# A change to a kernel

A Trainium2 kernel in raw Bass. Each change is traced through the code before it is run; then its result is given, and at the end why.

## The inputs

From the reference program:

~~~python
kernel_name = 'mk_conv_seq_d1_conv_nchw256_r2_e01132'
_drawn_inputs = setup_inputs
def setup_inputs(seed: int=0):
    np.random.seed(seed)
    _w = jnp.asarray
    def _rec_inputs():
        import jax
        import jax.numpy as jnp
        _gk = jax.random.key(seed)
        x = 7.22e-05 + 1 * jax.random.normal(jax.random.fold_in(_gk, 1), (8, 128, 32, 32), jnp.float32)
        return x
    x = _rec_inputs()
    def _L0_conv_setup():
        import jax, jax.numpy as jnp
        import numpy as np
        B, C, CI, H, W = (8, 128, 64, 32, 32)
        key = jax.random.key(seed)
        ks = jax.random.split(key, 8)
        s = 0.05
        return {'x': jax.random.normal(ks[0], (B, C, H, W), dtype=jnp.float32), 'Wq': jax.random.normal(ks[1], (CI, C), dtype=jnp.float32) * s, 'bq': jax.random.normal(ks[2], (CI,), dtype=jnp.float32) * s, 'Wk': jax.random.normal(ks[3], (CI, C), dtype=jnp.float32) * s, 'bk': jax.random.normal(ks[4], (CI,), dtype=jnp.float32) * s, 'Wv': jax.random.normal(ks[5], (C, C), dtype=jnp.float32) * s, 'bv': jax.random.normal(ks[6], (C,), dtype=jnp.float32) * s, 'gamma': jnp.zeros((1,), dtype=jnp.float32) + 0.5}
    _L0_conv_all = _L0_conv_setup()
    _L0_conv_in = {k: v for k, v in _L0_conv_all.items() if k in ('Wq', 'bq', 'Wk', 'bk', 'Wv', 'bv', 'gamma')}
    del _L0_conv_all
    return {'x': x, 'L0_conv_Wq': _L0_conv_in['Wq'], 'L0_conv_bq': _L0_conv_in['bq'], 'L0_conv_Wk': _L0_conv_in['Wk'], 'L0_conv_bk': _L0_conv_in['bk'], 'L0_conv_Wv': _L0_conv_in['Wv'], 'L0_conv_bv': _L0_conv_in['bv'], 'L0_conv_gamma': _L0_conv_in['gamma']}
def setup_inputs(seed=0):
    import zlib
    import numpy as np
    out = dict(_drawn_inputs(seed))
    spreads = {}
    factors = {'L0_conv_bq': 4.162, 'L0_conv_bk': 8.0}
    for name, (base, spread) in spreads.items():
        noise = np.random.default_rng([zlib.crc32(name.encode()), seed]).standard_normal(out[name].shape)
        drawn = base * np.exp(spread * noise) if base else spread * noise
        out[name] = jnp.asarray(drawn.astype(out[name].dtype))
    for name, factor in factors.items():
        out[name] = (out[name] * factor).astype(out[name].dtype)
    return out
~~~

## The kernel

This version passes the check below. Parts that the changes do not touch are left out, as marked.

~~~python
from collections import namedtuple
from contextlib import ExitStack
import concourse.bass as bass
import concourse.mybir as mybir
BATCHES = 8
CHANNELS = 128
HEAD = 64
PIXELS = 32 * 32
TILE = 128
CHUNK = 512
CHUNKS = PIXELS // CHUNK
TILES = PIXELS // TILE
CHUNK_TILES = CHUNK // TILE
STEPS = CHUNKS * TILES
AHEAD = 2
HALVES = 2
HALF_TILES = CHUNK_TILES // HALVES
RING = 4
# ... lines 19 to 25 stand in the diff
    2: (["mx6a"], ["mx6b"]),
    3: (["mx7a", "mx7b"], []),
    4: ([], ["qk_next"]),
    5: (["mt1"], []),
    6: (["v0_next"], []),
    7: (["out_prev"], []),
    8: ([], []),
    9: (["mx0a_next"], ["mx0b_next"]),
    10: (["mx1a_next"], ["mx1b_next"]),
    11: (["mx2a_next"], ["mx2b_next"]),
    12: (["mx3a_next", "mx3b_next"], []),
    13: ([], ["mt0_next"]),
# ... lines 38 to 47 stand in the diff
def bank_order(bank, jobs):
    return [j for j in jobs if bank in banks_of(j)]
Batch = namedtuple("Batch", "pair parity")
def index(b):
    return 2 * b.pair + b.parity
def after(b):
    return Batch(b.pair, 1) if b.parity == 0 else Batch(b.pair + 1, 0)
def before(b):
    return Batch(b.pair, 0) if b.parity == 1 else Batch(b.pair - 1, 1)
def over_batches(engine, batch_body):
    batch_body(Batch(0, 0), False, True)
    with engine.Fori(0, BATCHES // 2 - 1) as pair:
        batch_body(Batch(pair, 1), True, True)
        batch_body(Batch(pair + 1, 0), True, True)
    batch_body(Batch(BATCHES // 2 - 1, 1), True, False)
def lo_count(b, k):
    mine = [i for i in range(STEPS) if (i in POOL_STEPS) == (k in POOL_STEPS)]
    return len(mine) * index(b) + mine.index(k) + 1
def mx_count(b, job):
    return 2 * TILES * index(b) + 2 * int(job[2]) + "ab".index(job[3]) + 1
def jobs_of(step, has_prev, has_next):
    return [[j for j in jobs if (has_prev or j != "out_prev") and (has_next or not j.endswith("_next"))]
            for jobs in JOBS[step]]
def all_jobs(has_prev, has_next):
    return [j for step in range(STEPS) for jobs in jobs_of(step, has_prev, has_next) for j in jobs]
def wait(engine, semaphore, count):
    if isinstance(count, int) and count <= 0:
# ... lines 75 to 91 stand in the diff
    bf16 = mybir.dt.bfloat16
    ALU = mybir.AluOpType
    ACT = mybir.ActivationFunctionType
    AX = mybir.AxisListType
    x_dram = x.rearrange("b c h w -> b c (h w)")
    out_dram = out.rearrange("b c h w -> b c (h w)")
    with ExitStack() as ctx:
        def sbuf(name, shape, dtype):
            return ctx.enter_context(nc.sbuf_tensor(name, shape, dtype))
        def psum(name, shape, dtype):
            return ctx.enter_context(nc.psum_tensor(name, shape, dtype))
        def sem(name):
            return ctx.enter_context(nc.semaphore(name))
        identity = sbuf("identity", [128, 128], fp32)
        identity_r = sbuf("identity_r", [128, 128], fp32r)
        w_qk = sbuf("w_qk", [2 * HEAD, CHANNELS], fp32)
# ... lines 108 to 114 stand in the diff
        x_sb = sbuf("x_sb", [CHANNELS, 2, PIXELS], fp32)
        x_bias = sbuf("x_bias", [CHANNELS, 2, PIXELS], fp32)
        v_full = sbuf("v_full", [TILE, 2, CHUNK_TILES, CHANNELS], fp32)
        qk_hi = sbuf("qk_hi", [2 * HEAD, PIXELS], fp32r)
        qk_lo = sbuf("qk_lo", [2 * HEAD, PIXELS], fp32r)
        q_hihi = [sbuf(f"q_hihi{p}", [128, PIXELS], fp32r) for p in range(2)]
        k_hilo = [sbuf(f"k_hilo{p}", [128, PIXELS], fp32r) for p in range(2)]
        q_lomax = [sbuf(f"q_lomax{p}", [128, PIXELS], fp32r) for p in range(2)]
        k_hione = [sbuf(f"k_hione{p}", [128, PIXELS], fp32r) for p in range(2)]
        values = [sbuf(f"values{p}", [TILE, TILES, VCOLS], fp32r) for p in range(2)]
        values_b = [sbuf(f"values_b{p}", [TILE, TILES, CHANNELS + 2], bf16) for p in range(2)]
        neg_max = sbuf("neg_max", [TILE, 2, TILES], fp32)
        neg_max_r = sbuf("neg_max_r", [TILE, TILES], fp32r)
        weight = sbuf("weight", [TILE, RING, CHUNK], fp32)
        weight_hi = sbuf("weight_hi", [TILE, RING, CHUNK], fp32r)
        weight_lo = sbuf("weight_lo", [TILE, RING, CHUNK], bf16)
        low_sum = sbuf("low_sum", [TILE, CHUNK_TILES, CHANNELS], fp32)
        total = sbuf("total", [TILE, CHUNK_TILES, CHANNELS], fp32)
        one_over = sbuf("one_over", [TILE, CHUNK_TILES], fp32)
        scaled = sbuf("scaled", [TILE, CHUNK_TILES, CHANNELS], fp32)
        y_sb = sbuf("y_sb", [CHANNELS, CHUNKS, CHUNK], fp32)
# ... lines 136 to 142 stand in the diff
        y_stored = [sem(f"y_stored{h}") for h in range(CHUNKS)]
        pool_setup = sem("pool_setup")
        x_bias_done = sem("x_bias_done")
        v_hi_done = sem("v_hi_done")
        v_lo_done = sem("v_lo_done")
        values_b_done = sem("values_b_done")
# ... lines 149 to 154 stand in the diff
        mt_done = sem("mt_done")
        scores_done = sem("scores_done")
# ... lines 157 to 168 stand in the diff
        weight_lo_done = sem("weight_lo_done")
        sums_freed = sem("sums_freed")
        y_done = sem("y_done")
        block = ctx.enter_context(nc.Block())
        def bank(i):
            return work[:, i * CHUNK:(i + 1) * CHUNK]
        def chunk(h):
# ... lines 176 to 181 stand in the diff
                n = index(b)
                return dram[n] if isinstance(n, int) else dram[bass.ds(sp.snap(n), 1)].rearrange("b c n -> (b c) n")
            def x_of(b):
                return image(x_dram, b)
            def load_x(b, source):
# ... lines 187 to 197 stand in the diff
            def store_y(b, h):
                place = image(out_dram, b)
                sp.wait_ge(y_done, CHUNKS * index(b) + h + 1)
                sp.dma_start(place[:, chunk(h)], y_sb[:, h]).then_inc(y_stored[h], 16)
            def batch(b, has_prev, has_next, load):
                if load:
                    source = x_of(after(after(b)))
                    sp.wait_ge(v_lo_done, CHUNKS * index(b) + CHUNKS)
                    load_x(after(after(b)), source)
                if has_next:
                    spread(after(b))
# ... lines 209 to 221 stand in the diff
                batch(Batch(pair + 1, 0), True, True, True)
            batch(Batch(2, 1), True, True, True)
            batch(Batch(3, 0), True, True, False)
            batch(Batch(3, 1), True, False, False)
            store_y(Batch(3, 1), 1)
            for h in range(CHUNKS):
                sp.wait_ge(y_stored[h], 16 * BATCHES)
        @block.gpsimd
        def _(pool):
            pool.memset(identity[:, :], 0.0).then_inc(pool_setup, 1)
            pool.wait_ge(pool_setup, 1)
            pool.affine_select(out=identity[:, :], in_=identity[:, :], compare_op=ALU.not_equal, fill=1.0,
                               base=0, pattern=[[-1, 128]], channel_multiplier=1).then_inc(pool_setup, 1)
            pool.wait_ge(pool_setup, IDENTITY_MADE)
            pool.tensor_scalar(identity_r[:, :], identity[:, :], 0.0, 1.0, ALU.add, ALU.mult).then_inc(pool_setup, 1)
            made = IDENTITY_MADE + 1
            for p in range(2):
                pool.wait_ge(pool_setup, made)
                pool.memset(values[p][:, :, 2 * CHANNELS:VCOLS].bitcast(fp32), 1.0).then_inc(pool_setup, 1)
                pool.memset(values_b[p][:, :, CHANNELS:CHANNELS + 2], 1.0).then_inc(pool_setup, 1)
                pool.wait_ge(pool_setup, made + 2)
                pool.memset(q_lomax[p][HEAD:128, :].bitcast(fp32), 0.0).then_inc(pool_setup, 1)
                pool.memset(k_hione[p][HEAD:128, :].bitcast(fp32), 0.0).then_inc(pool_setup, 1)
                pool.wait_ge(pool_setup, made + 4)
# ... lines 246 to 256 stand in the diff
            def split_values(b, half):
                tiles = slice(half * CHUNK_TILES, (half + 1) * CHUNK_TILES)
                c = CHUNKS * index(b) + half
                pool.wait_ge(v_full_done, c + 1)
                wait(pool, sums_step, STEPS * (index(b) - 1))
                pool.tensor_scalar(values[b.parity][:, tiles, CHANNELS:2 * CHANNELS], v_full[:, half], 0.0, 1.0,
                                   ALU.add, ALU.mult).then_inc(v_hi_done, 1)
                pool.tensor_scalar(values_b[b.parity][:, tiles, 0:CHANNELS], v_full[:, half], 0.0, 1.0,
                                   ALU.add, ALU.mult).then_inc(values_b_done, 1)
                pool.wait_ge(v_hi_done, c + 1)
                pool.tensor_tensor(values[b.parity][:, tiles, 0:CHANNELS], v_full[:, half],
                                   values[b.parity][:, tiles, CHANNELS:2 * CHANNELS], ALU.subtract).then_inc(v_lo_done, 1)
            def low_weights(b, k):
                g, r = STEPS * index(b) + k, k % RING
                pool.wait_ge(weight_hi_done, g + 1)
                wait(pool, sums_step, g - RING + 1)
                pool.tensor_tensor(weight_lo[:, r], weight[:, r], weight_hi[:, r], ALU.subtract).then_inc(weight_lo_pool_done, 1)
            def scale(b, h):
                pool.wait_ge(sums_freed, HALVES * (CHUNKS * index(b) + h + 1))
                wait(pool, out_turned, CHUNKS * index(b) + h)
                for it in range(CHUNK_TILES):
                    last = pool.tensor_scalar(scaled[:, it], total[:, it], one_over[:, it:it + 1], gamma_col[:, :],
                                              ALU.mult, ALU.mult)
                last.then_inc(scaled_done, 1)
            def batch(b, has_prev, has_next):
                for k in range(STEPS):
                    if k + 1 in POOL_STEPS:
                        low_weights(b, k + 1)
                    if k == 4 and has_prev:
                        scale(before(b), 1)
                    if k == 6 and has_next:
                        split_values(after(b), 0)
                    if k == 7 and has_next:
                        add_bias(after(b))
                    if k == 13:
                        scale(b, 0)
                    if k == 14 and has_next:
                        split_values(after(b), 1)
            add_bias(Batch(0, 0))
            for half in range(CHUNKS):
                split_values(Batch(0, 0), half)
            for n in range(BATCHES):
                batch(Batch(n // 2, n % 2), n > 0, n < BATCHES - 1)
# ... lines 300 to 316 stand in the diff
                    pe.wait_ge(neg_max_done, mx_count(n if job.endswith("_next") else b, job))
                elif job.startswith("mt"):
                    pe.wait_ge(max_rows_done, CHUNKS * index(n if job.endswith("_next") else b) + int(job[2]) + 1)
                elif job == "out_prev":
                    pe.wait_ge(y_done, CHUNKS * index(b))
                elif job == "out_this":
                    pe.wait_ge(y_done, CHUNKS * index(b) + 1)
# ... lines 324 to 348 stand in the diff
                last.then_inc(mt_done, 1)
            def turn_out(n, h, job, takes):
                pe.wait_ge(scaled_done, CHUNKS * index(n) + h + 1)
                take_bank(1, job, *takes)
                for it in range(CHUNK_TILES):
                    last = pe.transpose(bank(1)[:, tile(it)], scaled[:, it], identity[:, :])
                last.then_inc(out_turned, 1)
            def do_job(job, b, n, takes):
# ... lines 357 to 367 stand in the diff
                    turn_out(b, 0, job, takes)
            def score_tile(b, k):
# ... lines 370 to 377 stand in the diff
                          start=False, stop=True).then_inc(scores_done, 1)
            def weighted_sums(b, k):
                h, j, p, r = k // TILES, k % TILES, b.parity, k % RING
                g = STEPS * index(b) + k
                if j % CHUNK_TILES == 0 and h == 0:
                    half = j // CHUNK_TILES
                    pe.wait_ge(v_lo_done, CHUNKS * index(b) + half + 1)
                    pe.wait_ge(values_b_done, CHUNKS * index(b) + half + 1)
                pe.wait_ge(weight_hi_done, g + 1)
                def hi(it, stop=False):
                    return pe.matmul(sums[:, it, 0:VCOLS], weight_hi[:, r, tile(it)], values[p][:, j],
                                     start=(j == 0), stop=stop)
                def lo(it):
                    return pe.matmul(sums[:, it, CHANNELS:VCOLS], weight_lo[:, r, tile(it)], values_b[p][:, j],
                                     start=False, stop=False)
                if j < TILES - 1:
                    for it in range(CHUNK_TILES):
                        if j == 0 and it % HALF_TILES == 0:
                            wait(pe, sums_freed, HALVES * (CHUNKS * index(b) + h - 1) + it // HALF_TILES + 1)
                        hi(it)
                    pe.wait_ge(weight_lo_pool_done if k in POOL_STEPS else weight_lo_done, lo_count(b, k))
                    for it in range(CHUNK_TILES):
                        last = lo(it)
                    last.then_inc(sums_step, 1)
                else:
                    pe.wait_ge(weight_lo_pool_done if k in POOL_STEPS else weight_lo_done, lo_count(b, k))
                    for it in range(CHUNK_TILES):
                        last = lo(it)
                    last.then_inc(sums_step, 1)
                    for it in range(CHUNK_TILES):
# ... lines 408 to 417 stand in the diff
                for k in range(STEPS):
                    if k + AHEAD < STEPS:
                        score_tile(b, k + AHEAD)
                    elif has_next:
                        score_tile(after(b), k + AHEAD - STEPS)
                    ahead, behind = jobs_of(k, has_prev, has_next)
                    for job in ahead:
                        do_job(job, b, after(b), (b, (has_prev, has_next)))
                    weighted_sums(b, k)
                    for job in behind:
                        do_job(job, b, after(b), (b, (has_prev, has_next)))
            over_batches(pe, batch)
            last_batch = Batch(BATCHES // 2 - 1, 1)
            pe.wait_ge(scaled_done, CHUNKS * BATCHES)
            wait_read_out(1, "out_this", last_batch)
            for it in range(CHUNK_TILES):
                last = pe.transpose(bank(1)[:, tile(it)], scaled[:, it], identity[:, :])
# ... lines 435 to 458 stand in the diff
                done = act.activation(q_lomax[n.parity][HEAD:HEAD + 1, chunk(h)], bank(0)[0:1, :], ACT.Copy)
                done.then_inc(max_rows_done, 1)
            def do_job(job, b, n):
# ... lines 462 to 468 stand in the diff
                act.wait_ge(weight_lo_pool_done if k in POOL_STEPS else weight_lo_done, lo_count(b, k))
            def exponentials(b, k):
                g, r = STEPS * index(b) + k, k % RING
                act.wait_ge(scores_done, g + 1)
                if k >= RING:
                    wait_low(b, k - RING)
                elif not isinstance(index(b), int) or index(b) > 0:
                    wait_low(before(b), k - RING + STEPS)
                act.activation(weight[:, r], scores[:, k % 2], ACT.Exp)
                wait(act, sums_step, g - RING + 1)
                act.activation(weight_hi[:, r], scores[:, k % 2], ACT.Exp).then_inc(weight_hi_done, 1)
            def take_low_sum(b, h):
                for half in range(HALVES):
                    c = HALVES * (CHUNKS * index(b) + h) + half
                    its = slice(half * HALF_TILES, (half + 1) * HALF_TILES)
# ... lines 484 to 493 stand in the diff
                for k in range(STEPS):
                    if k == 0 and has_prev:
                        take_low_sum(before(b), 1)
                    if k == TILES:
                        take_low_sum(b, 0)
                    if k + AHEAD < STEPS:
                        exponentials(b, k + AHEAD)
                    elif has_next:
                        exponentials(after(b), k + AHEAD - STEPS)
                    for job in sum(jobs_of(k, has_prev, has_next), []):
                        do_job(job, b, after(b))
            over_batches(act, batch)
# ... lines 506 to 533 stand in the diff
                dve.wait_ge(x_bias_done, index(n) + 1)
                wait(dve, y_stored[h], 16 * index(n))
                done = dve.tensor_tensor(y_sb[:, h], bank(1), x_bias[:, n.parity, chunk(h)], ALU.add)
                done.then_inc(y_done, 1)
            def do_job(job, b, n):
# ... lines 539 to 545 stand in the diff
                    finish(b, 0)
            def low_weights(b, k):
                g, r = STEPS * index(b) + k, k % RING
                dve.wait_ge(weight_hi_done, g + 1)
                wait(dve, sums_step, g - RING + 1)
                dve.tensor_tensor(weight_lo[:, r], weight[:, r], weight_hi[:, r], ALU.subtract).then_inc(weight_lo_done, 1)
            def add_sums(b, h):
                for half in range(HALVES):
                    c = HALVES * (CHUNKS * index(b) + h) + half
                    its = slice(half * HALF_TILES, (half + 1) * HALF_TILES)
                    dve.wait_ge(low_sum_done, c + 1)
                    if half == 0:
                        wait(dve, scaled_done, CHUNKS * index(b) + h)
# ... lines 559 to 566 stand in the diff
                    if k == 0 and has_prev:
                        add_sums(before(b), 1)
                    if k == TILES:
                        add_sums(b, 0)
                    if k + 1 < STEPS:
                        if k + 1 not in POOL_STEPS:
                            low_weights(b, k + 1)
                    elif has_next:
                        low_weights(after(b), 0)
                    for job in sum(jobs_of(k, has_prev, has_next), []):
                        do_job(job, b, after(b))
            over_batches(dve, batch)
            last_batch = Batch(BATCHES // 2 - 1, 1)
            add_sums(last_batch, 1)
            finish(last_batch, 1)
_INS = ["x", "L0_conv_Wq", "L0_conv_bq", "L0_conv_Wk", "L0_conv_bk", "L0_conv_Wv", "L0_conv_bv", "L0_conv_gamma"]
_OUT = (BATCHES, CHANNELS, 32, 32)
def kernel(**inputs):
    import numpy as np
    import concourse.bacc as bacc
    from concourse.bass_utils import run_bass_kernel_spmd
    nc = bacc.Bacc("TRN2", target_bir_lowering=False, num_devices=1)
    arrays, args = {}, []
    for name in _INS:
        a = np.ascontiguousarray(inputs[name])
        arrays[f"in_{name}"] = a
        args.append(nc.dram_tensor(f"in_{name}", a.shape, mybir.dt.from_np(a.dtype), kind="ExternalInput").ap())
    args.append(nc.dram_tensor("out_0", _OUT, mybir.dt.float32, kind="ExternalOutput").ap())
# ... lines 595 to 597 left out
~~~

## The check

Each version is built for the chip and then run in the instruction-level simulator with its race detector on. The run must end, and the outputs must be finite and agree with the reference within bounds. A version can fail by a data race, a semaphore race, a deadlock, NaN or inf, wrong values, a read of memory that it has not written, or a refusal by the build. The simulator fills memory that was never written with NaN and refuses most reads of bytes that still belong to an earlier tile.

## Change 1, to the kernel above

~~~diff
--- before.py
+++ after.py
@@ -19,7 +19,6 @@
 VCOLS = 2 * CHANNELS + 2
 IDENTITY_MADE = 2
 SETUP_MADE = 14
-WEIGHT_LOADS = 7
 JOBS = {
     0: (["mx4a", "mx4b"], []),
     1: (["mx5a"], ["mx5b"]),
@@ -38,10 +37,10 @@
     14: (["v1_next"], []),
     15: (["out_this"], []),
 }
-PROLOGUE_JOBS = ["qk_next", "v0_next", "v1_next", "mx0a_next", "mx0b_next", "mx1a_next", "mx1b_next",
-                 "mx2a_next", "mx2b_next", "mx3a_next", "mx3b_next", "mt0_next"]
+FIRST = ["k0", "q0", "k1", "q1"]
+FIRST_LO = ["k0", "k1", "q0", "q1"]
 POOL_STEPS = (1, 2, 3, 4, 10, 11, 12, 13)
-SPREAD_MX, SPREAD_REST = 4 * 16, 2 * 16
+SPREAD_MX, SPREAD_REST = 4, 2
 BANKS = {"qk": (0, 1), "v0": (0,), "v1": (0,), "mt0": (0,), "mt1": (0,), "out": (1,)}
 def banks_of(job):
     return ("ab".index(job[3]),) if job.startswith("mx") else BANKS[job.split("_")[0]]
@@ -75,17 +74,17 @@
         return
     engine.wait_ge(semaphore, count)
 def job_before(bank, job, b, has_prev, has_next):
-    prologue = bank_order(bank, PROLOGUE_JOBS)
-    if b is None:
-        i = prologue.index(job)
-        return (prologue[i - 1], None) if i else (None, None)
     order = bank_order(bank, all_jobs(has_prev, has_next))
     i = order.index(job)
     if i:
         return order[i - 1], b
     if not has_prev:
-        return prologue[-1], None
+        return None, None
     return bank_order(bank, all_jobs(True, True))[-1], before(b)
+def loads(b, each=1):
+    return 16 * each * (b.pair + b.parity)
+def qk_count(b, h):
+    return CHUNKS * (index(b) - 1) + h + 1
 def attention_program(nc, x, Wq, bq, Wk, bk, Wv, bv, gamma, out):
     fp32 = mybir.dt.float32
     fp32r = mybir.dt.float32r
@@ -108,7 +107,12 @@
         w_v = sbuf("w_v", [CHANNELS, CHANNELS], fp32)
         w_qk_t = sbuf("w_qk_t", [CHANNELS, 2 * HEAD], fp32)
         w_v_t = sbuf("w_v_t", [CHANNELS, CHANNELS], fp32)
+        w_kk_t = sbuf("w_kk_t", [CHANNELS, 2, HEAD], fp32)
+        w_qq_t = sbuf("w_qq_t", [CHANNELS, 2, HEAD], fp32)
         b_qk = sbuf("b_qk", [2 * HEAD, 1], fp32)
+        b_kk = sbuf("b_kk", [2 * HEAD, 1], fp32)
+        b_qq = sbuf("b_qq", [2 * HEAD, 1], fp32)
+        exp_of_identity = sbuf("exp_of_identity", [128, 1], fp32)
         b_v = sbuf("b_v", [CHANNELS, 1], fp32)
         gamma_col = sbuf("gamma_col", [128, 1], fp32)
         gamma_bv = sbuf("gamma_bv", [128, 1], fp32)
@@ -136,7 +140,10 @@
         scores = psum("scores", [TILE, 2, CHUNK], fp32)
         sums = psum("sums", [TILE, CHUNK_TILES, CHUNK], fp32)
         work = psum("work", [128, 2 * CHUNK], fp32)
-        weights_loaded = sem("weights_loaded")
+        w_qk_loaded = sem("w_qk_loaded")
+        biases_loaded = sem("biases_loaded")
+        rest_loaded = sem("rest_loaded")
+        first_x_loaded = [sem(f"first_x_loaded{h}") for h in range(CHUNKS)]
         x_loaded = [sem(f"x_loaded{p}") for p in range(2)]
         spread_mx = [sem(f"spread_mx{p}") for p in range(2)]
         spread_rest = [sem(f"spread_rest{p}") for p in range(2)]
@@ -149,6 +156,7 @@
         weight_lo_pool_done = sem("weight_lo_pool_done")
         scaled_done = sem("scaled_done")
         w_turned = sem("w_turned")
+        first_done = sem("first_done")
         qk_done = sem("qk_done")
         v_done = sem("v_done")
         mx_done = sem("mx_done")
@@ -157,12 +165,16 @@
         sums_step = sem("sums_step")
         sums_done = sem("sums_done")
         out_turned = sem("out_turned")
+        first_hi_done = sem("first_hi_done")
+        first_ones_done = sem("first_ones_done")
         qk_hi_done = sem("qk_hi_done")
         v_full_done = sem("v_full_done")
         weight_hi_done = sem("weight_hi_done")
         low_sum_done = sem("low_sum_done")
         max_rows_done = sem("max_rows_done")
         w_ready = sem("w_ready")
+        b_ready = sem("b_ready")
+        first_lo_done = sem("first_lo_done")
         qk_lo_done = sem("qk_lo_done")
         neg_max_done = sem("neg_max_done")
         neg_max_r_done = sem("neg_max_r_done")
@@ -176,6 +188,12 @@
             return slice(h * CHUNK, (h + 1) * CHUNK)
         def tile(t):
             return slice(t * TILE, (t + 1) * TILE)
+        def wait_x(engine, b):
+            if not isinstance(index(b), int) or index(b) > 0:
+                engine.wait_ge(x_loaded[b.parity], loads(b))
+            else:
+                for h in range(CHUNKS):
+                    engine.wait_ge(first_x_loaded[h], 16)
         @block.sync
         def _(sp):
             def image(dram, b):
@@ -187,11 +205,11 @@
                 sp.dma_start(x_sb[:, b.parity], source).then_inc(x_loaded[b.parity], 16)
             def spread(b):
                 p = b.parity
-                sp.wait_ge(qk_hi_done, CHUNKS * index(b) + CHUNKS)
+                sp.wait_ge(qk_hi_done, qk_count(b, CHUNKS - 1))
                 sp.dma_start(k_hilo[p][0:HEAD, :].bitcast(fp32), qk_hi[HEAD:2 * HEAD, :].bitcast(fp32)).then_inc(spread_mx[p], 16)
                 sp.dma_start(q_hihi[p][0:HEAD, :].bitcast(fp32), qk_hi[0:HEAD, :].bitcast(fp32)).then_inc(spread_mx[p], 16)
                 sp.dma_start(q_hihi[p][HEAD:2 * HEAD, :].bitcast(fp32), qk_hi[0:HEAD, :].bitcast(fp32)).then_inc(spread_mx[p], 16)
-                sp.wait_ge(qk_lo_done, CHUNKS * index(b) + CHUNKS)
+                sp.wait_ge(qk_lo_done, qk_count(b, CHUNKS - 1))
                 sp.dma_start(k_hilo[p][HEAD:2 * HEAD, :].bitcast(fp32), qk_lo[HEAD:2 * HEAD, :].bitcast(fp32)).then_inc(spread_mx[p], 16)
                 sp.dma_start(q_lomax[p][0:HEAD, :].bitcast(fp32), qk_lo[0:HEAD, :].bitcast(fp32)).then_inc(spread_rest[p], 16)
                 sp.dma_start(k_hione[p][0:HEAD, :].bitcast(fp32), qk_hi[HEAD:2 * HEAD, :].bitcast(fp32)).then_inc(spread_rest[p], 16)
@@ -209,13 +227,15 @@
                 if has_prev:
                     store_y(before(b), 1)
                 store_y(b, 0)
-            load_x(Batch(0, 0), x_of(Batch(0, 0)))
-            sp.dma_start(b_qk[0:HEAD, :], bq.rearrange("(p a) -> p a", a=1)).then_inc(weights_loaded, 16)
-            sp.dma_start(b_qk[HEAD:2 * HEAD, :], bk.rearrange("(p a) -> p a", a=1)).then_inc(weights_loaded, 16)
-            sp.dma_start(b_v[:, :], bv.rearrange("(p a) -> p a", a=1)).then_inc(weights_loaded, 16)
-            sp.dma_start(gamma_col[:, :], gamma.rearrange("(p a) -> p a", a=1).broadcast_to([128, 1])).then_inc(weights_loaded, 16)
+            sp.dma_start(x_sb[:, 0, chunk(0)], x_dram[0][:, chunk(0)]).then_inc(first_x_loaded[0], 16)
+            for half in range(2):
+                sp.dma_start(b_qq[half * HEAD:(half + 1) * HEAD, :],
+                             bq.rearrange("(p a) -> p a", a=1)).then_inc(biases_loaded, 16)
+            sp.dma_start(x_sb[:, 0, chunk(1)], x_dram[0][:, chunk(1)]).then_inc(first_x_loaded[1], 16)
+            sp.dma_start(w_v[:, :], Wv).then_inc(rest_loaded, 16)
+            sp.dma_start(b_v[:, :], bv.rearrange("(p a) -> p a", a=1)).then_inc(rest_loaded, 16)
+            sp.dma_start(gamma_col[:, :], gamma.rearrange("(p a) -> p a", a=1).broadcast_to([128, 1])).then_inc(rest_loaded, 16)
             load_x(Batch(0, 1), x_of(Batch(0, 1)))
-            spread(Batch(0, 0))
             batch(Batch(0, 0), False, True, True)
             with sp.Fori(0, BATCHES // 2 - 2) as pair:
                 batch(Batch(pair, 1), True, True, True)
@@ -246,11 +266,11 @@
                 pool.memset(k_hione[p][HEAD:HEAD + 1, :].bitcast(fp32), 1.0).then_inc(pool_setup, 1)
                 made += 5
             pool.wait_ge(pool_setup, made)
-            pool.wait_ge(weights_loaded, 16 * WEIGHT_LOADS)
+            pool.wait_ge(rest_loaded, 3 * 16)
             pool.tensor_scalar(gamma_bv[:, :], b_v[:, :], gamma_col[:, :], 1.0, ALU.mult, ALU.mult).then_inc(pool_setup, 1)
             pool.wait_ge(pool_setup, SETUP_MADE)
             def add_bias(b):
-                pool.wait_ge(x_loaded[b.parity], 16 * b.pair + 16)
+                wait_x(pool, b)
                 wait(pool, y_done, CHUNKS * (index(b) - 1))
                 pool.tensor_scalar(x_bias[:, b.parity], x_sb[:, b.parity], gamma_bv[:, :], 1.0,
                                    ALU.add, ALU.mult).then_inc(x_bias_done, 1)
@@ -300,17 +320,12 @@
             scale(Batch(BATCHES // 2 - 1, 1), 1)
         @block.tensor
         def _(pe):
-            pe.wait_ge(pool_setup, IDENTITY_MADE)
-            pe.wait_ge(weights_loaded, 16 * WEIGHT_LOADS)
-            pe.transpose(bank(0)[:, 0:128], w_qk[:, :], identity[:, :]).then_inc(w_turned, 1)
-            pe.transpose(bank(1)[:, 0:128], w_v[:, :], identity[:, :]).then_inc(w_turned, 1)
-            pe.wait_ge(w_ready, 2)
             def wait_read_out(bank_used, job, b):
                 n = Batch(0, 0) if b is None else after(b)
                 if job is None:
-                    pe.wait_ge(w_ready, 2)
+                    pe.wait_ge(*((max_rows_done, 1) if bank_used == 0 else (first_lo_done, len(FIRST_LO))))
                 elif job == "qk_next":
-                    pe.wait_ge(qk_lo_done, CHUNKS * index(n) + bank_used + 1)
+                    pe.wait_ge(qk_lo_done, qk_count(n, bank_used))
                 elif job in ("v0_next", "v1_next"):
                     pe.wait_ge(v_full_done, CHUNKS * index(n) + int(job[1]) + 1)
                 elif job.startswith("mx"):
@@ -324,25 +339,19 @@
             def take_bank(i, job, b, flags):
                 wait_read_out(i, *job_before(i, job, b, *flags))
             def project_qk(n, takes):
-                pe.wait_ge(x_loaded[n.parity], 16 * n.pair + 16)
+                wait_x(pe, n)
                 for h in range(CHUNKS):
                     take_bank(h, "qk_next", *takes)
                     pe.matmul(bank(h), w_qk_t[:, :], x_sb[:, n.parity, chunk(h)], start=True, stop=True).then_inc(qk_done, 1)
-            def project_v(n, half, takes):
-                pe.wait_ge(x_loaded[n.parity], 16 * n.pair + 16)
-                take_bank(0, f"v{half}_next", *takes)
+            def project_v(n, half, place):
                 for t in range(CHUNK_TILES):
-                    last = pe.matmul(bank(0)[:, tile(t)], x_sb[:, n.parity, tile(half * CHUNK_TILES + t)], w_v_t[:, :],
+                    last = pe.matmul(place[:, tile(t)], x_sb[:, n.parity, tile(half * CHUNK_TILES + t)], w_v_t[:, :],
                                      start=True, stop=True)
                 last.then_inc(v_done, 1)
-            def max_scores(n, job, takes):
-                p, t, h = n.parity, int(job[2]), "ab".index(job[3])
-                pe.wait_ge(spread_mx[p], SPREAD_MX * n.pair + SPREAD_MX)
-                take_bank(h, job, *takes)
-                pe.matmul(bank(h), q_hihi[p][:, tile(t)], k_hilo[p][:, chunk(h)], start=True, stop=True).then_inc(mx_done, 1)
-            def turn_max(n, h, job, takes):
-                pe.wait_ge(neg_max_r_done, CHUNKS * index(n) + h + 1)
-                take_bank(0, job, *takes)
+            def max_scores(n, t, h, place):
+                p = n.parity
+                pe.matmul(place, q_hihi[p][:, tile(t)], k_hilo[p][:, chunk(h)], start=True, stop=True).then_inc(mx_done, 1)
+            def turn_max(h):
                 for t in range(CHUNK_TILES):
                     last = pe.transpose(bank(0)[0:1, tile(t)].bitcast(fp32r), neg_max_r[:, h * CHUNK_TILES + t:h * CHUNK_TILES + t + 1],
                                         identity_r[:, :])
@@ -357,11 +366,20 @@
                 if job == "qk_next":
                     project_qk(n, takes)
                 elif job in ("v0_next", "v1_next"):
-                    project_v(n, int(job[1]), takes)
+                    wait_x(pe, n)
+                    take_bank(0, job, *takes)
+                    project_v(n, int(job[1]), bank(0))
                 elif job.startswith("mx"):
-                    max_scores(n if job.endswith("_next") else b, job, takes)
+                    if job.endswith("_next"):
+                        pe.wait_ge(spread_mx[n.parity], loads(n, SPREAD_MX))
+                    half = "ab".index(job[3])
+                    take_bank(half, job, *takes)
+                    max_scores(n if job.endswith("_next") else b, int(job[2]), half, bank(half))
                 elif job.startswith("mt"):
-                    turn_max(n if job.endswith("_next") else b, int(job[2]), job, takes)
+                    m, h = n if job.endswith("_next") else b, int(job[2])
+                    pe.wait_ge(neg_max_r_done, CHUNKS * index(m) + h + 1)
+                    take_bank(0, job, *takes)
+                    turn_max(h)
                 elif job == "out_prev":
                     turn_out(before(b), 1, job, takes)
                 elif job == "out_this":
@@ -370,8 +388,8 @@
                 h, j, p = k // TILES, k % TILES, b.parity
                 if k % TILES == 0:
                     pe.wait_ge(max_rows_done, CHUNKS * index(b) + h + 1)
-                if k == 0:
-                    pe.wait_ge(spread_rest[p], SPREAD_REST * b.pair + SPREAD_REST)
+                if k == 0 and (not isinstance(index(b), int) or index(b) > 0):
+                    pe.wait_ge(spread_rest[p], loads(b, SPREAD_REST))
                 wait(pe, weight_hi_done, STEPS * index(b) + k - 1)
                 pe.matmul(scores[:, k % 2], k_hilo[p][:, tile(j)], q_hihi[p][:, chunk(h)], start=True, stop=False)
                 pe.matmul(scores[:, k % 2], k_hione[p][:, tile(j)], q_lomax[p][:, chunk(h)],
@@ -408,10 +426,39 @@
                         last = hi(it, stop=True)
                         if it % HALF_TILES == HALF_TILES - 1:
                             last.then_inc(sums_done, 1)
-            for job in PROLOGUE_JOBS:
-                if job == "mt0_next":
-                    pe.wait_ge(pool_setup, SETUP_MADE)
-                do_job(job, None, Batch(0, 0), (None, (False, False)))
+            pe.wait_ge(pool_setup, IDENTITY_MADE)
+            pe.wait_ge(w_qk_loaded, 2 * 16)
+            pe.transpose(bank(0)[:, 0:128], w_qk[:, :], identity[:, :]).then_inc(w_turned, 1)
+            def project_first(name):
+                h = int(name[1])
+                place = scores[:, h] if name[0] == "k" else bank(h)
+                pe.wait_ge(first_x_loaded[h], 16)
+                pe.matmul(place, (w_kk_t if name[0] == "k" else w_qq_t)[:, :].rearrange("c a m -> c (a m)"),
+                          x_sb[:, 0, chunk(h)], start=True, stop=True).then_inc(first_done, 1)
+            for name in FIRST[:3]:
+                pe.wait_ge(w_ready, 1 if name[0] == "k" else 3)
+                project_first(name)
+            pe.wait_ge(rest_loaded, 3 * 16)
+            pe.transpose(bank(1)[:, 0:128], w_v[:, :], identity[:, :]).then_inc(w_turned, 1)
+            pe.wait_ge(first_hi_done, FIRST.index("q0") + 1)
+            pe.wait_ge(first_lo_done, FIRST_LO.index("k0") + 1)
+            for t in range(CHUNK_TILES):
+                max_scores(Batch(0, 0), t, 0, sums[:, t])
+            pe.wait_ge(first_lo_done, FIRST_LO.index("k1") + 1)
+            for t in range(CHUNK_TILES):
+                pe.wait_ge(neg_max_done, t + 1)
+                max_scores(Batch(0, 0), t, 1, sums[:, t])
+            pe.wait_ge(w_ready, 4)
+            project_first(FIRST[3])
+            pe.wait_ge(first_ones_done, CHUNKS)
+            for half in range(CHUNKS):
+                project_v(Batch(0, 0), half, scores[:, half])
+            pe.wait_ge(neg_max_r_done, 1)
+            pe.wait_ge(pool_setup, SETUP_MADE)
+            pe.wait_ge(first_lo_done, FIRST_LO.index("q0") + 1)
+            turn_max(0)
+            pe.wait_ge(first_hi_done, len(FIRST))
+            pe.wait_ge(v_full_done, CHUNKS)
             for k in range(AHEAD):
                 score_tile(Batch(0, 0), k)
             def batch(b, has_prev, has_next):
@@ -435,24 +482,26 @@
             last.then_inc(out_turned, 1)
         @block.scalar
         def _(act):
-            act.dma_start(w_qk[0:HEAD, :], Wq).then_inc(weights_loaded, 16)
-            act.dma_start(w_qk[HEAD:2 * HEAD, :], Wk).then_inc(weights_loaded, 16)
-            act.dma_start(w_v[:, :], Wv).then_inc(weights_loaded, 16)
-            act.wait_ge(weights_loaded, 16 * WEIGHT_LOADS)
+            act.dma_start(w_qk[HEAD:2 * HEAD, :], Wk).then_inc(w_qk_loaded, 16)
+            act.dma_start(w_qk[0:HEAD, :], Wq).then_inc(w_qk_loaded, 16)
+            for half in range(2):
+                act.dma_start(b_kk[half * HEAD:(half + 1) * HEAD, :],
+                              bk.rearrange("(p a) -> p a", a=1)).then_inc(biases_loaded, 16)
+            act.wait_ge(pool_setup, IDENTITY_MADE)
+            act.activation(exp_of_identity[:, :], identity[:, 0:1], ACT.Exp)
             def round_qk(n):
                 for h in range(CHUNKS):
-                    act.wait_ge(qk_done, CHUNKS * index(n) + h + 1)
+                    act.wait_ge(qk_done, qk_count(n, h))
                     if h == 0:
                         m = before(n)
-                        if not isinstance(index(n), int) or index(n) > 0:
-                            act.wait_ge(spread_rest[m.parity], SPREAD_REST * m.pair + SPREAD_REST)
-                            act.wait_ge(spread_mx[m.parity], SPREAD_MX * m.pair + SPREAD_MX)
+                        wait(act, spread_rest[m.parity], loads(m, SPREAD_REST))
+                        wait(act, spread_mx[m.parity], loads(m, SPREAD_MX))
                     act.activation(qk_hi[:, chunk(h)], bank(h), ACT.Identity, bias=b_qk[:, :]).then_inc(qk_hi_done, 1)
-            def take_v(n, half):
+            def take_v(n, half, place):
                 c = CHUNKS * index(n) + half
                 act.wait_ge(v_done, c + 1)
                 wait(act, v_lo_done, c - 1)
-                act.activation(v_full[:, half], bank(0).rearrange("p (t c) -> p t c", c=CHANNELS),
+                act.activation(v_full[:, half], place.rearrange("p (t c) -> p t c", c=CHANNELS),
                                ACT.Copy).then_inc(v_full_done, 1)
             def write_max_rows(n, h):
                 act.wait_ge(mt_done, CHUNKS * index(n) + h + 1)
@@ -462,7 +511,7 @@
                 if job == "qk_next":
                     round_qk(n)
                 elif job in ("v0_next", "v1_next"):
-                    take_v(n, int(job[1]))
+                    take_v(n, int(job[1]), bank(0))
                 elif job.startswith("mt"):
                     write_max_rows(n if job.endswith("_next") else b, int(job[2]))
             def wait_low(b, k):
@@ -484,10 +533,22 @@
                     act.wait_ge(sums_done, c + 1)
                     wait(act, sums_freed, c - HALVES + 1)
                     act.activation(low_sum[:, its], sums[:, its, 0:CHANNELS], ACT.Copy).then_inc(low_sum_done, 1)
-            for job in PROLOGUE_JOBS:
-                if job == "mt0_next":
-                    act.wait_ge(pool_setup, SETUP_MADE)
-                do_job(job, None, Batch(0, 0))
+            act.wait_ge(biases_loaded, 4 * 16)
+            for i, name in enumerate(FIRST):
+                h = int(name[1])
+                act.wait_ge(first_done, i + 1)
+                if name[0] == "k":
+                    act.activation(k_hilo[0][:, chunk(h)], scores[:, h], ACT.Identity, bias=b_kk[:, :]).then_inc(first_hi_done, 1)
+                else:
+                    act.activation(q_hihi[0][:, chunk(h)], bank(h), ACT.Identity, bias=b_qq[:, :]).then_inc(first_hi_done, 1)
+                if name == "k1":
+                    for i in range(CHUNKS):
+                        act.activation(k_hione[0][0:HEAD, chunk(i)], scores[0:HEAD, i], ACT.Identity,
+                                       bias=b_kk[0:HEAD, :]).then_inc(first_ones_done, 1)
+            for half in range(CHUNKS):
+                take_v(Batch(0, 0), half, scores[:, half])
+            act.wait_ge(pool_setup, SETUP_MADE)
+            write_max_rows(Batch(0, 0), 0)
             for k in range(AHEAD):
                 exponentials(Batch(0, 0), k)
             def batch(b, has_prev, has_next):
@@ -506,28 +567,21 @@
             take_low_sum(Batch(BATCHES // 2 - 1, 1), 1)
         @block.vector
         def _(dve):
-            for i, w in enumerate((w_qk_t, w_v_t)):
-                dve.wait_ge(w_turned, i + 1)
-                done = dve.tensor_copy(w[:, :], bank(i)[:, 0:128])
-                done.then_inc(w_ready, 1)
-            dve.wait_ge(weights_loaded, 16 * WEIGHT_LOADS)
             def rest_of_qk(n):
                 for h in range(CHUNKS):
-                    dve.wait_ge(qk_hi_done, CHUNKS * index(n) + h + 1)
+                    dve.wait_ge(qk_hi_done, qk_count(n, h))
                     done = dve.scalar_tensor_tensor(qk_lo[:, chunk(h)], bank(h), b_qk[:, :], qk_hi[:, chunk(h)],
                                                     ALU.add, ALU.subtract)
                     done.then_inc(qk_lo_done, 1)
-            def maximum(n, job):
-                t, h = int(job[2]), "ab".index(job[3])
-                dve.wait_ge(mx_done, mx_count(n, job))
-                dve.reduce_max(neg_max[:, h, t:t + 1], bank(h), AX.X, negate=True).then_inc(neg_max_done, 1)
-                if t % CHUNK_TILES == CHUNK_TILES - 1 and h == 1:
-                    c = CHUNKS * index(n) + t // CHUNK_TILES
-                    cols = slice(t + 1 - CHUNK_TILES, t + 1)
-                    dve.wait_ge(neg_max_done, mx_count(n, job))
-                    wait(dve, mt_done, c - 1)
-                    dve.tensor_tensor(neg_max_r[:, cols], neg_max[:, 0, cols], neg_max[:, 1, cols],
-                                      ALU.min).then_inc(neg_max_r_done, 1)
+            def maximum(t, h, place):
+                dve.reduce_max(neg_max[:, h, t:t + 1], place, AX.X, negate=True).then_inc(neg_max_done, 1)
+            def round_max(n, chunk_of):
+                c = CHUNKS * index(n) + chunk_of
+                cols = slice(chunk_of * CHUNK_TILES, (chunk_of + 1) * CHUNK_TILES)
+                dve.wait_ge(neg_max_done, 2 * CHUNK_TILES * (c + 1))
+                wait(dve, mt_done, c - 1)
+                dve.tensor_tensor(neg_max_r[:, cols], neg_max[:, 0, cols], neg_max[:, 1, cols],
+                                  ALU.min).then_inc(neg_max_r_done, 1)
             def finish(n, h):
                 c = CHUNKS * index(n) + h
                 dve.wait_ge(out_turned, c + 1)
@@ -539,7 +593,11 @@
                 if job == "qk_next":
                     rest_of_qk(n)
                 elif job.startswith("mx"):
-                    maximum(n if job.endswith("_next") else b, job)
+                    m, t, h = n if job.endswith("_next") else b, int(job[2]), "ab".index(job[3])
+                    dve.wait_ge(mx_done, mx_count(m, job))
+                    maximum(t, h, bank(h))
+                    if t % CHUNK_TILES == CHUNK_TILES - 1 and h == 1:
+                        round_max(m, t // CHUNK_TILES)
                 elif job == "out_prev":
                     finish(before(b), 1)
                 elif job == "out_this":
@@ -559,8 +617,43 @@
                     dve.reciprocal(one_over[:, its], sums[:, its, 2 * CHANNELS])
                     dve.tensor_tensor(total[:, its], sums[:, its, CHANNELS:2 * CHANNELS], low_sum[:, its],
                                       ALU.add).then_inc(sums_freed, 1)
-            for job in PROLOGUE_JOBS:
-                do_job(job, None, Batch(0, 0))
+            def turned_twice(cols):
+                return bank(0)[:, cols].rearrange("c (a m) -> c a m", a=1).broadcast_to([CHANNELS, 2, HEAD])
+            dve.wait_ge(w_turned, 1)
+            dve.tensor_copy(w_kk_t[:, :], turned_twice(slice(HEAD, 2 * HEAD))).then_inc(w_ready, 1)
+            dve.tensor_copy(w_qq_t[:, :], turned_twice(slice(0, HEAD))).then_inc(w_ready, 1)
+            dve.tensor_copy(w_qk_t[:, :], bank(0)[:, 0:2 * HEAD]).then_inc(w_ready, 1)
+            dve.wait_ge(biases_loaded, 4 * 16)
+            dve.tensor_copy(b_qk[0:HEAD, :], b_qq[0:HEAD, :]).then_inc(b_ready, 1)
+            dve.tensor_copy(b_qk[HEAD:2 * HEAD, :], b_kk[HEAD:2 * HEAD, :]).then_inc(b_ready, 1)
+            def first_lo(name):
+                h = int(name[1])
+                dve.wait_ge(first_hi_done, FIRST.index(name) + 1)
+                if name[0] == "k":
+                    low = slice(HEAD, 2 * HEAD)
+                    done = dve.scalar_tensor_tensor(k_hilo[0][low, chunk(h)], scores[low, h], b_kk[low, :],
+                                                    k_hilo[0][low, chunk(h)], ALU.add, ALU.subtract)
+                else:
+                    done = dve.scalar_tensor_tensor(q_lomax[0][0:HEAD, chunk(h)], bank(h)[0:HEAD, :], b_qq[0:HEAD, :],
+                                                    q_hihi[0][0:HEAD, chunk(h)], ALU.add, ALU.subtract)
+                done.then_inc(first_lo_done, 1)
+            def first_maximum(t, h):
+                dve.wait_ge(mx_done, h * CHUNK_TILES + t + 1)
+                maximum(t, h, sums[:, t])
+            first_lo("k0")
+            first_maximum(0, 0)
+            first_maximum(1, 0)
+            dve.wait_ge(w_turned, 2)
+            dve.tensor_copy(w_v_t[:, :], bank(1)[:, 0:128]).then_inc(w_ready, 1)
+            first_lo("k1")
+            first_maximum(2, 0)
+            first_maximum(3, 0)
+            first_maximum(0, 1)
+            first_lo("q0")
+            for t in range(1, CHUNK_TILES):
+                first_maximum(t, 1)
+            round_max(Batch(0, 0), 0)
+            first_lo("q1")
             low_weights(Batch(0, 0), 0)
             def batch(b, has_prev, has_next):
                 for k in range(STEPS):
~~~

### Trace

1. The diff, hunk by hunk.
 - Constants: `WEIGHT_LOADS` and `PROLOGUE_JOBS` go. `FIRST`, `FIRST_LO` come. `SPREAD_MX, SPREAD_REST` become 4, 2.
 - `job_before` returns `None, None` for a bank's first job. `loads` and `qk_count` are new.
 - SBUF: `w_kk_t`, `w_qq_t`, `b_kk`, `b_qq`, `exp_of_identity`. `weights_loaded` is split into several semaphores, and `first_*` and `b_ready` are added.
 - `wait_x` is new. SP loads image 0 in two chunks, and `spread(Batch(0, 0))` is gone.
 - Pool waits for `rest_loaded` and uses `wait_x`.
 - PE, ACT, DVE: helpers take a place. A hand-written prologue uses `scores`, `sums` and both `work` banks.

2. Counts. Do the shifted counts match the increments? `x_loaded[0]` now starts with image 2: `loads(Batch(1, 0))` = 16*(1+0) = 16, its first load. `x_loaded[1]`: Batch(0,1) gives 16, Batch(3,1) gives 64, for images 1, 3, 5, 7. `spread_mx[0]` for image 2: 16*4*1 = 64, four DMAs. `spread_rest[1]` for image 7: 32*4 = 128. For image 6 it is 32*3 = 96 on parity 0, after images 2, 4, 6. `qk_count(Batch(0,1), 0)` = 1, the first `qk_done`; image 7 ends at 14, with seven images of two. In `round_qk(1)`, `loads(m)` is 0 and `wait` returns; nothing has read `qk_hi` then. Closed.
 Others: the prologue gives `mx_done` 8, `neg_max_done` 8, `v_done` 2, `v_full_done` 2, `mt_done` 1, `max_rows_done` 1. `mx4a` of batch 0 waits for 2*4+0+1 = 9; `mt1` for `max_rows_done` 2. These continue without a gap.

3. Loads. `w_qk_loaded` gets 2*16 and is waited at 32. `biases_loaded` gets two DMAs from SP and two from ACT, waited at 64. `rest_loaded` gets three, waited at 48. Each wait asks for the full total, so no partial completion meets it. `first_x_loaded[h]` has one DMA each. Who writes each new weight and bias name: `b_qq` by SP in both halves, `b_kk` by ACT in both halves, `w_kk_t` and `w_qq_t` by DVE from bank 0 after `w_turned` 1.

4. Weight order on PE and DVE. k0 waits `w_ready` 1 (`w_kk_t`), q0 waits 3. Bank 0 holds the turned weights until `w_qk_t` is copied, which is the third increment, so q0 overwrites it safely. k1 goes to `scores[:, 1]`. `w_v` is turned into bank 1; q1 waits `w_ready` 4 before overwriting bank 1. Closed.

5. ACT's `for i in range(CHUNKS)` inside `for i, name in enumerate(FIRST)` reuses `i`. Is the wait for q1 wrong? `enumerate` rebinds `i` to 3 before `act.wait_ge(first_done, i + 1)`, so it is 4. Closed.

6. k path. ACT writes `k_hilo[0]` chunk h on all 128 partitions as rounded K, twice. DVE's `first_lo("k0")` waits `first_hi_done` 1 and replaces rows 64:128 with the rest. `first_lo("k1")` waits 3. Rows 0:64 are high and rows 64:128 low, the layout of `spread`. ACT then writes `k_hione[0][0:HEAD]` from `scores[0:HEAD, i]` with the same bias and rounding. `q_hihi` is high in both halves, `q_lomax[0:HEAD]` is the rest. The formulas agree with the old layout.
 Question: ACT reads `scores[0:64, 1]` while DVE may read `scores[64:128, 1]`. Is that a bank collision? The Trainium skill's page on PSUM (Partial Sum Buffer) says collisions are per bank and 32-partition quadrant and that different quadrants of one bank run clean. These are quadrants 0-1 against 2-3. The full-height ACT read of each chunk precedes the DVE read by `first_hi_done`. Closed by the slices `low` and `0:HEAD`.

7. Operand legality. `scalar_tensor_tensor` for k: PSUM, scalar and SBUF input all start at partition 64; for q at 0. One tensor input is from PSUM. In place, same elements. The broadcast read `turned_twice` steps 0 in a free dimension. `w_kk_t` flattened to 128 contiguous columns is fp32 against fp32 x, as with `w_qk_t`. Nothing on GpSimd touches PSUM.

8. Maxima. h=0, t=0..3: `q_hihi` tile t is chunk 0, waited by `first_hi_done` 2; `k_hilo` chunk 0 by `first_lo_done` 1. Outputs are four banks of `sums`. For h=1: `first_lo_done` 2, and `neg_max_done` t+1 before rewriting `sums[:, t]`. DVE order is (0,0),(1,0),(2,0),(3,0),(0,1)..., so the count t+1 names exactly (t,0). DVE waits `h * CHUNK_TILES + t + 1` = 1..8, in PE's order. `round_max` waits 2*4*1 = 8. Closed.

9. Is there a wait cycle? DVE after (1,0) waits `w_turned` 2, which PE issued before any `max_scores`. PE waits `first_lo_done` 2; DVE reaches it needing `mx_done` 2, already issued. DVE (0,1) needs 5, PE gives it after `neg_max_done` 1. PE's q1 needs `w_ready` 4, given earlier. `first_ones_done` 2 comes before ACT waits for q1. `first_lo("q1")` needs `first_hi_done` 4, given after q1. ACT's `take_v` precedes `write_max_rows`, and PE's `project_v` precedes `turn_max(0)`. Pool's setup needs only `rest_loaded`. No cycle.

10. Reuse of `scores` by V. The readers are ACT (`first_ones_done` 2 covers its earlier reads too) and DVE k0, k1 (`first_lo_done` 2). `w_v_t` by `w_ready` 4; both x chunks waited in k0 and k1. `score_tile` rewrites `scores` after `v_full_done` 2. Closed.

11. Reuse of the others. `sums`: `weighted_sums` waits nothing in batch 0, as -1 and 0 are skipped. DVE's last read is (3,1), and PE waits `neg_max_r_done` 1, issued after all eight maxima. Bank 0: `turn_max(0)` waits for `first_lo` of q0 (count 3), which follows ACT's read; the first job `mx4a` waits `max_rows_done` 1. Bank 1: `mx4b` waits `first_lo_done` 4, after both q1 readers. Closed.

12. First scores without `spread_rest`: `k_hione` by `first_ones_done` 2, memset rows by `SETUP_MADE`, `q_lomax` chunk 0 by count 3, row 64 by `max_rows_done` 1. Chunk 1 of `q_lomax` is first read by `score_tile` 8 at k=6, after `mx4b` of step 0 waited for 4. `mx4a` reads `q_hihi` tile 4, covered by `first_hi_done` 4.

13. `b_ready` has no waiter. Is `b_qk` read too early? DVE writes it before `first_lo("k0")`. ACT's first read follows `qk_done` 1, whose PE matmul follows `neg_max_done` waits on later DVE increments. DVE's own read in `rest_of_qk` waits `qk_hi_done`, at the end of that chain. Both reads are ordered.

14. `x_sb` parity 0 is overwritten by image 2 after `v_lo_done` 2. That follows `project_v`, which PE issues after all q and k matmuls; the skill's tensor page says matmuls complete in program order. The `x_bias` read is earlier on Pool. Since Pool's cores are not a mutual barrier, does each core's `add_bias` finish first? A completion needs all cores, and each core does its share in order, so `v_lo_done` covers it.

15. SBUF growth is about 1 KiB per partition; semaphores rise by nine. Neither is near a limit. `exp_of_identity` is never read, and its input is ordered by `IDENTITY_MADE`.

16. Weighing: no fault was found. The riskiest new access is the reuse of `sums` for maxima before `weighted_sums`, closed by `pe.wait_ge(neg_max_r_done, 1)`. Next is the half-height sharing of `scores` banks, closed by disjoint quadrants. The forecast is a pass.

Verdict before the run: it passes the check (chance of passing: 88 in 100).

### Result

The version passed the check.

## Why change 1 passed

A near version failed with a data race:

~~~text
PsumBankConflict: PSUM bank conflict (core 0): PE WRITE(work) and the earlier DVE READ(work) both use PSUM bank 6, partitions 0-31, and nothing orders them: the earlier instruction is DVE instruction #3 and engine PE is only synchronized with DVE instructions through #2.
Prior Instruction I-2696 : DVE TensorCopy out=[dt.float32@w_qk_t_set:[[128, 128], [1, 128]]] in=[dt.float32@work_set:[[1024, 128], [1, 128]]]  update:S[w_ready]++1
[cut]
~~~

From that version to this one:

~~~diff
--- before.py
+++ after.py
@@ -228,6 +228,9 @@
                     store_y(before(b), 1)
                 store_y(b, 0)
-            for h in range(CHUNKS):
-                sp.dma_start(x_sb[:, 0, chunk(h)], x_dram[0][:, chunk(h)]).then_inc(first_x_loaded[h], 16)
+            sp.dma_start(x_sb[:, 0, chunk(0)], x_dram[0][:, chunk(0)]).then_inc(first_x_loaded[0], 16)
+            for half in range(2):
+                sp.dma_start(b_qq[half * HEAD:(half + 1) * HEAD, :],
+                             bq.rearrange("(p a) -> p a", a=1)).then_inc(biases_loaded, 16)
+            sp.dma_start(x_sb[:, 0, chunk(1)], x_dram[0][:, chunk(1)]).then_inc(first_x_loaded[1], 16)
             sp.dma_start(w_v[:, :], Wv).then_inc(rest_loaded, 16)
             sp.dma_start(b_v[:, :], bv.rearrange("(p a) -> p a", a=1)).then_inc(rest_loaded, 16)
@@ -433,6 +436,6 @@
                 pe.matmul(place, (w_kk_t if name[0] == "k" else w_qq_t)[:, :].rearrange("c a m -> c (a m)"),
                           x_sb[:, 0, chunk(h)], start=True, stop=True).then_inc(first_done, 1)
-            pe.wait_ge(w_ready, 2)
             for name in FIRST[:3]:
+                pe.wait_ge(w_ready, 1 if name[0] == "k" else 3)
                 project_first(name)
             pe.wait_ge(rest_loaded, 3 * 16)
@@ -482,8 +485,7 @@
             act.dma_start(w_qk[HEAD:2 * HEAD, :], Wk).then_inc(w_qk_loaded, 16)
             act.dma_start(w_qk[0:HEAD, :], Wq).then_inc(w_qk_loaded, 16)
-            for b_twice, bias in ((b_kk, bk), (b_qq, bq)):
-                for half in range(2):
-                    act.dma_start(b_twice[half * HEAD:(half + 1) * HEAD, :],
-                                  bias.rearrange("(p a) -> p a", a=1)).then_inc(biases_loaded, 16)
+            for half in range(2):
+                act.dma_start(b_kk[half * HEAD:(half + 1) * HEAD, :],
+                              bk.rearrange("(p a) -> p a", a=1)).then_inc(biases_loaded, 16)
             act.wait_ge(pool_setup, IDENTITY_MADE)
             act.activation(exp_of_identity[:, :], identity[:, 0:1], ACT.Exp)
~~~

The tightest place is bank 0 of `work`. It holds the turned q/k weights, which DVE reads three times: for `w_kk_t`, for `w_qq_t` and for `w_qk_t`. PE then writes the first q projection over them, since `place` is `bank(h)` for a q name. `pe.wait_ge(w_ready, 1 if name[0] == "k" else 3)` makes q0 wait for the third copy. The k projections go to `scores`, so one increment is enough for them.

The near version had a single `pe.wait_ge(w_ready, 2)`. That covers both stationary operands but not the last reader of the bank. Its message fits: the earlier instruction is I-2696, the `TensorCopy` into `w_qk_t`, "DVE instruction #3", while PE is synchronized only "through #2". The later PE write is likely q0's matmul, the first write to bank 0 after that wait; the printed message does not name it.

The rule, from the message and the PSUM page, is that two engines on one bank and quadrant must be ordered. Other reuses are ordered too, among them `sums` by `neg_max_r_done` before `weighted_sums`, `scores` by `first_ones_done`, `first_lo_done` and `v_full_done`, and bank 1 by `w_ready` 4 and later `first_lo_done` 4.

The trace in hindsight. The forecast was right. Step 4 decided it: it gave q0's wait as 3, tied the third increment to the `w_qk_t` copy, and so closed the place where the near version broke. The last step ranked the `sums` reuse as riskiest instead.

Step 11 is false in "`weighted_sums` waits nothing in batch 0": counts -1 and 0 belong to h = 0, while h = 1 waits for `sums_freed` 1 and 2. Its conclusion stands, because h = 0 comes first. Step 2 is loose in "`mt1` for `max_rows_done` 2": on PE `mt1` waits for `neg_max_r_done` 2 and on ACT for `mt_done` 2, and `max_rows_done` 2 is what its read-out gives and `score_tile` 8 waits for; the count still continues without a gap. The other recounts agree, among them `qk_count` 1 to 14, `first_lo_done` 1 to 4, `mx_done` 8 and nine more semaphores.

The pass settles, for the simulator, the half-height reads of `scores` and the missing `b_ready` waiter; a chip run of either is not run.

To carry over. When a prologue writes a matmul result into a PSUM bank that still holds earlier data, count the wait to the last reader of that bank, including copies whose result the matmul does not use.
